# Expert FFN: regrouped per-block schedule on the tensor, scalar and vector queues

A Trainium2 kernel in raw Bass, reviewed for correctness before it was run.

## The reference

~~~python
import numpy as np
import jax
import jax.numpy as jnp
def _softmax(x, axis=-1):
    return jax.nn.softmax(x, axis=axis)
def _gelu(x):
    return jax.nn.gelu(x, approximate=True)
def _silu(x):
    return jax.nn.silu(x)
def _sigmoid(x):
    return jax.nn.sigmoid(x)
def _layernorm(x, axis=-1, eps=1e-05):
    m = jnp.mean(x, axis=axis, keepdims=True)
    v = jnp.var(x, axis=axis, keepdims=True)
    return (x - m) / jnp.sqrt(v + eps)
def _scatter_add(tgt, idx, src, axis=0):
    return tgt.at[idx].add(src)
def _segment_sum(src, seg, n):
    return jax.ops.segment_sum(src, seg, n)
kernel_name = 'mk_cond_seq_d1_seqx_r4_e78fef'
def setup_inputs(seed: int=0):
    np.random.seed(seed)
    _w = jnp.asarray
    def _rec_inputs():
        import jax
        import jax.numpy as jnp
        _rk = jax.random.key(seed)
        x = -0.0002928 + 1 * jax.random.normal(jax.random.fold_in(_rk, 1), (32, 64, 256), jnp.float32)
        _lenS = 64 - jax.random.randint(jax.random.fold_in(_rk, 7), (32,), 0, max(1, 64 // 4) + 1, jnp.int32)
        _lenS2 = 64 - jax.random.randint(jax.random.fold_in(_rk, 8), (32,), 0, max(1, 64 // 4) + 1, jnp.int32)
        itok_B_0_7 = jax.random.randint(jax.random.fold_in(_rk, 11), (32,), 0, 8, jnp.int32)
        return (x, itok_B_0_7)
    x, itok_B_0_7 = _rec_inputs()
    def _L0_cond_setup():
        import jax, jax.numpy as jnp
        import numpy as np
        E, H, I = (8, 256, 1024)
        B, S = (4, 256)
        LN_EPS = 1e-12
        key = jax.random.key(seed)
        ks = jax.random.split(key, 8)
        x = jax.random.normal(ks[0], (B, S, H), dtype=jnp.float32)
        expert_idx = jax.random.randint(ks[1], (B,), 0, E, dtype=jnp.int64)
        Wi = jax.random.normal(ks[2], (E, H, I), dtype=jnp.float32) * 0.02
        bi = jnp.zeros((E, I), dtype=jnp.float32)
        Wo = jax.random.normal(ks[3], (E, I, H), dtype=jnp.float32) * 0.02
        bo = jnp.zeros((E, H), dtype=jnp.float32)
        gamma = jnp.ones((E, H), dtype=jnp.float32)
        beta = jnp.zeros((E, H), dtype=jnp.float32)
        return {'input_tensor': x, 'expert_idx': expert_idx, 'Wi': Wi, 'bi': bi, 'Wo': Wo, 'bo': bo, 'gamma': gamma, 'beta': beta}
    _L0_cond_all = _L0_cond_setup()
    _L0_cond_in = {k: v for k, v in _L0_cond_all.items() if k in ('Wi', 'bi', 'Wo', 'bo', 'gamma', 'beta')}
    del _L0_cond_all
    return {'x': x, 'itok_B_0_7': itok_B_0_7, 'L0_cond_Wi': _L0_cond_in['Wi'], 'L0_cond_bi': _L0_cond_in['bi'], 'L0_cond_Wo': _L0_cond_in['Wo'], 'L0_cond_bo': _L0_cond_in['bo'], 'L0_cond_gamma': _L0_cond_in['gamma'], 'L0_cond_beta': _L0_cond_in['beta']}
def reference(x, itok_B_0_7, L0_cond_Wi, L0_cond_bi, L0_cond_Wo, L0_cond_bo, L0_cond_gamma, L0_cond_beta):
    import jax
    import jax.numpy as jnp
    def _L0_cond_ref(input_tensor, expert_idx, Wi, bi, Wo, bo, gamma, beta):
        import jax, jax.numpy as jnp
        import numpy as np
        E, H, I = (8, 256, 1024)
        B, S = (4, 256)
        LN_EPS = 1e-12
        Wi_b = Wi[expert_idx]
        bi_b = bi[expert_idx]
        Wo_b = Wo[expert_idx]
        bo_b = bo[expert_idx]
        g_b = gamma[expert_idx]
        be_b = beta[expert_idx]
        h = jax.nn.gelu(jnp.einsum('bsh,bhi->bsi', input_tensor, Wi_b) + bi_b[:, None, :], approximate=False)
        o = jnp.einsum('bsi,bih->bsh', h, Wo_b) + bo_b[:, None, :]
        r = o + input_tensor
        mu = jnp.mean(r, axis=-1, keepdims=True)
        var = jnp.mean(jnp.square(r - mu), axis=-1, keepdims=True)
        y = (r - mu) * jax.lax.rsqrt(var + LN_EPS)
        return y * g_b[:, None, :] + be_b[:, None, :]
    x = _L0_cond_ref(x, itok_B_0_7, L0_cond_Wi, L0_cond_bi, L0_cond_Wo, L0_cond_bo, L0_cond_gamma, L0_cond_beta)
    return x
_drawn_inputs = setup_inputs
def setup_inputs(seed=0):
    import zlib
    import numpy as np
    out = dict(_drawn_inputs(seed))
    spreads = {'L0_cond_bi': (0.0, 0.1),
     'L0_cond_bo': (0.0, 0.1),
     'L0_cond_gamma': (1.0, 0.2),
     'L0_cond_beta': (0.0, 0.1)}
    factors = {}
    for name, (base, spread) in spreads.items():
        noise = np.random.default_rng([zlib.crc32(name.encode()), seed]).standard_normal(out[name].shape)
        drawn = base * np.exp(spread * noise) if base else spread * noise
        out[name] = jnp.asarray(drawn.astype(out[name].dtype))
    for name, factor in factors.items():
        out[name] = (out[name] * factor).astype(out[name].dtype)
    return out
~~~

## The kernel before

This version passed the check below.

~~~python
from contextlib import ExitStack
import concourse.bass as bass
from concourse import mybir
FP32 = mybir.dt.float32
FP32R = mybir.dt.float32r
I32 = mybir.dt.int32
ALU = mybir.AluOpType
ACT = mybir.ActivationFunctionType
P = 128
LN_EPS = 1e-12
RAW_BANKS = ()
def expert_ffn(nc, xr, xt, idx, wi, wo, par, out):
    B = idx.shape[0]
    S, H = xr.shape[1:]
    E = wi.shape[0]
    IC = wo.shape[2] // H
    HC = H // P
    QUAD = 4
    N = QUAD * S
    MIN_BLOCKS = E
    MAX_BLOCKS = E + (B - 1) // QUAD
    SLOTS = QUAD * MAX_BLOCKS
    FIRST = QUAD * E
    LATER = SLOTS - FIRST
    ROWS = B + SLOTS
    BANKS = IC // 2
    SPLIT = [q for q in range(BANKS) if q not in RAW_BANKS]
    NS = len(SPLIT)
    SPLIT_CHUNKS = 2 * NS
    assert SPLIT == list(range(NS)) and NS >= 2
    WO_PIECES = [(0, IC // 2), (IC // 2, SPLIT_CHUNKS)]
    WARM_UP = (5, 4, 2)
    PIECE = 2048
    WI_RING, WO_RING, PAR_RING, XT_RING, X_RING = 3, 3, 4, 3, 6
    T_EXPERT, T_BLOCKS = SLOTS, SLOTS + MAX_BLOCKS - E
    T_ALL = T_BLOCKS + 1
    FAR = 1024.0
    ctx = ExitStack()
    with ctx:
        def sb(name, shape, dt=FP32):
            return ctx.enter_context(nc.sbuf_tensor(name, shape, dt))
        def pb(name, shape, dt=FP32):
            return ctx.enter_context(nc.psum_tensor(name, shape, dt))
        def sem(name):
            return ctx.enter_context(nc.semaphore(name))
        wi_in = sb("wi_in", [P, WI_RING, IC, HC, P])
        wi_hi = sb("wi_hi", [P, 2, IC, HC, P], FP32R)
        wi_lo = sb("wi_lo", [P, 2, IC, HC, P], FP32R)
        wo_in = sb("wo_in", [P, WO_RING, IC, H])
        wo_r = sb("wo_r", [P, 2, SPLIT_CHUNKS, 2, H], FP32R)
        params = sb("params", [P, PAR_RING, 3 * H + IC])
        xT_in = sb("xT_in", [P, XT_RING, QUAD, HC, S])
        xT_r = sb("xT_r", [P, 2, HC, 2, N], FP32R)
        xs = sb("xs", [P, X_RING, 2, H])
        h_hi = sb("h_hi", [P, 2, SPLIT_CHUNKS, N], FP32R)
        h_lo = sb("h_lo", [P, 2, SPLIT_CHUNKS, N], FP32R)
        h_first = sb("h_first", [P, IC, N])
        h_raw = sb("h_raw", [P, 2, max(1, IC - SPLIT_CHUNKS), N])
        r = sb("r", [P, 2, H])
        centred = sb("centred", [P, 2, H])
        stats = sb("stats", [P, 2, 6])
        meanvar = sb("meanvar", [P, 2, 2])
        total = sb("total", [P, 2])
        less_mean = sb("less_mean", [P, 2])
        squares = sb("squares", [P, H])
        deviation = sb("deviation", [P, 2])
        var_eps = sb("var_eps", [P, 2])
        minus_half = sb("minus_half", [P, 1])
        first_bias = sb("first_bias", [P, 2, IC])
        rstd = sb("rstd", [P, 2])
        warm = sb("warm", [P, P])
        gelu_of_any = sb("gelu_of_any", [P, 1])
        idx_i = sb("idx_i", [B, B + 1], I32)
        key = sb("key", [B, B + 1])
        same = sb("same", [B, B])
        after = sb("after", [B, B])
        before = sb("before", [B, B])
        ones = sb("ones", [B, P])
        rank = sb("rank", [B, 1])
        mine = sb("mine", [B, E, QUAD])
        placed = sb("placed", [B, SLOTS])
        fours = sb("fours", [B, MAX_BLOCKS - E])
        is_lead = sb("is_lead", [B, MAX_BLOCKS - E])
        lead = sb("lead", [B, 1])
        not_later = sb("not_later", [B, 1])
        shift = sb("shift", [B, 1])
        slot_of = sb("slot_of", [B, 1])
        leads_block = sb("leads_block", [B, MAX_BLOCKS - E])
        expert_iota = sb("expert_iota", [B, E, QUAD])
        place_iota = sb("place_iota", [B, E, QUAD])
        slot_iota = sb("slot_iota", [B, LATER])
        sample_less = sb("sample_less", [B, SLOTS])
        table_base = sb("table_base", [1, T_ALL])
        table = sb("table", [1, T_ALL], I32)
        row_base = sb("row_base", [P, SLOTS // 2])
        row_of = sb("row_of", [P, SLOTS // 2], I32)
        preact = pb("preact", [P, BANKS, 512])
        sums_ps = pb("sums_ps", [P, 2, 2, 512])
        tab_ps, later_ps = sums_ps[:, 1, 0, :], sums_ps[:, 1, 1, :]
        idx_loaded = sem("idx_loaded")
        wi_loaded = [sem(f"wi_loaded{i}") for i in range(WI_RING)]
        first_wi_loaded = [[sem(f"first_wi_loaded{t}_{i}") for i in range(2)] for t in range(2)]
        first_wo_loaded = [sem(f"first_wo_loaded{i}") for i in range(2)]
        first_bias_loaded = sem("first_bias_loaded")
        wo_loaded = [sem(f"wo_loaded{i}") for i in range(WO_RING)]
        par_loaded = [sem(f"par_loaded{i}") for i in range(PAR_RING)]
        xT_loaded = [sem(f"xT_loaded{i}") for i in range(XT_RING)]
        x_loaded = [sem(f"x_loaded{i}") for i in range(X_RING)]
        stored = [sem(f"stored{i}") for i in range(X_RING)]
        const_step = sem("const_step")
        fills_done = sem("fills_done")
        sort_step = sem("sort_step")
        ranked = sem("ranked")
        permuted = sem("permuted")
        samples_ready = sem("samples_ready")
        table_ready = sem("table_ready")
        spread = sem("spread")
        rows_ready = sem("rows_ready")
        wi_hi_done = sem("wi_hi_done")
        wi_lo_done = sem("wi_lo_done")
        wo_hi_done = sem("wo_hi_done")
        wo_lo_done = [sem(f"wo_lo_done{i}") for i in range(2)]
        x_hi_done = sem("x_hi_done")
        x_ready = sem("x_ready")
        preact_ready = sem("preact_ready")
        gelu_done = sem("gelu_done")
        h_hi_done = sem("h_hi_done")
        h_lo_done = sem("h_lo_done")
        sums_part = sem("sums_part")
        xs_ready = sem("xs_ready")
        sums_taken = sem("sums_taken")
        stats_done = sem("stats_done")
        mean_done = sem("mean_done")
        deviation_done = sem("deviation_done")
        var_ready = sem("var_ready")
        rstd_ready = sem("rstd_ready")
        centred_done = sem("centred_done")
        y_ready = sem("y_ready")
        block = ctx.enter_context(nc.Block())
        def wi_piece(piece):
            return piece * IC // 2, (piece + 1) * IC // 2
        def wi_count(t, piece):
            return 2 * (t - 1) + piece + 1
        def flat(tile, i, chunks):
            return tile[:, i, chunks[0]:chunks[1], :, :].rearrange("p c k n -> p (c k n)")
        def loads_of(t, ring):
            return 16 * (t // ring + 1)
        def entry(eng, at, hi, lo=0):
            return eng.value_load(table[0:1, at:at + 1], min_val=lo, max_val=hi)
        def samples(eng, t):
            at = QUAD * t
            return nc.values_load_multi_w_load_instructions(
                table[0:1, at:at + QUAD], engines=[eng.engine], min_val=0, max_val=ROWS - 1,
                skip_runtime_bounds_check_because="the sort places rows 0 to ROWS - 1")[1]
        def expert(eng, t):
            if t < E:
                return t
            at = T_EXPERT + t - E
            return nc.values_load(table[0:1, at:at + 1], engines=[eng.engine], min_val=0, max_val=E - 1,
                                  skip_runtime_bounds_check_because="the sort places experts 0 to E - 1")
        def row(which, t):
            return params[:, t % PAR_RING, which * H:(which + 1) * H]
        def x_got(t):
            return xT_in[:, t % XT_RING, :, :, :].rearrange("p j k s -> p k j s")
        def x_part(t, part):
            return xT_r[:, t % 2, :, part, :].rearrange("p k (j s) -> p k j s", j=QUAD)
        def slot(t, j):
            return xs[(j % 2) * S:(j % 2 + 1) * S, t % X_RING, j // 2, :]
        def load_wi(eng, t, e):
            if t == WI_RING:
                eng.wait_ge(preact_ready, BANKS)
            elif t > WI_RING:
                eng.wait_ge(wi_lo_done, wi_count(t - WI_RING, 1))
            eng.dma_start(flat(wi_in, t % WI_RING, (0, IC)),
                          wi[bass.ds(e, 1), :, :].rearrange("o p f -> (o p) f"), max_dma_last_dim=PIECE).then_inc(wi_loaded[t % WI_RING], 16)
        def load_wo(eng, t, e):
            if t > WO_RING:
                for piece in range(2):
                    eng.wait_ge(wo_lo_done[piece], t - WO_RING)
            if t == WO_RING or t > WO_RING and RAW_BANKS:
                eng.wait_ge(sums_part, 4 * (t - WO_RING) + 4)
            eng.dma_start(wo_in[:, t % WO_RING, :, :].rearrange("p c h -> p (c h)"),
                          wo[bass.ds(e, 1), :, :].rearrange("o p f -> (o p) f"), max_dma_last_dim=PIECE).then_inc(wo_loaded[t % WO_RING], 16)
        def load_params(eng, t, e):
            if t >= PAR_RING:
                eng.wait_ge(y_ready, 2 * (t - PAR_RING) + 2)
            eng.dma_start(params[:, t % PAR_RING, :],
                          par[bass.ds(e, 1), :, :].rearrange("o p f -> (o p) f"), max_dma_last_dim=PIECE).then_inc(par_loaded[t % PAR_RING], 16)
        def load_xT(eng, t, slots=range(QUAD)):
            if t == XT_RING:
                eng.wait_ge(preact_ready, BANKS)
            elif t > XT_RING:
                eng.wait_ge(x_ready, t - XT_RING)
            rows = samples(eng, t)
            for j in slots:
                eng.dma_start(xT_in[:, t % XT_RING, j, :, :].rearrange("p k s -> p (k s)"),
                              xt[bass.ds(rows[j], 1), :, :].rearrange("o p f -> (o p) f")).then_inc(
                                  xT_loaded[t % XT_RING], 16)
        def rows_of(t, tile):
            return bass.IndirectOffsetOnAxis(ap=row_of[:, 2 * t + tile:2 * t + tile + 1], axis=0)
        def load_x(pool, t):
            if t >= X_RING:
                pool.wait_ge(stored[t % X_RING], 4 * loads_of(t - X_RING, X_RING))
            for tile in range(2):
                pool.indirect_dma_start(xs[:, t % X_RING, tile, :], None, xr.rearrange("o s h -> (o s) h"),
                                        rows_of(t, tile)).then_inc(x_loaded[t % X_RING], 16)
        def store(eng, t, slots):
            rows = samples(eng, t)
            for j in slots:
                eng.wait_ge(y_ready, 2 * t + j // 2 + 1)
                eng.dma_start(out[bass.ds(rows[j], 1), :, :].rearrange("o s h -> (o s) h"), slot(t, j)).then_inc(
                    stored[t % X_RING], 16)
        def from_block(eng, n, t, iteration, end, jump_first=False):
            if t == MAX_BLOCKS:
                end(t)
            elif t == MIN_BLOCKS or jump_first:
                with eng.If(n > t):
                    iteration(t, t + 1)
                    from_block(eng, n, t + 1, iteration, end, jump_first)
                    eng.nop()
                with eng.Else():
                    end(t)
                    eng.nop()
            else:
                with eng.If(n < t + 1):
                    end(t)
                    eng.nop()
                with eng.Else():
                    iteration(t, t + 1)
                    from_block(eng, n, t + 1, iteration, end, jump_first)
                    eng.nop()
        def with_next(eng, n, t, iteration, end):
            if t + 1 == MAX_BLOCKS:
                iteration(t, False)
                end(t + 1)
            elif t + 1 == MIN_BLOCKS:
                with eng.If(n > t + 1):
                    iteration(t, True)
                    with_next(eng, n, t + 1, iteration, end)
                    eng.nop()
                with eng.Else():
                    iteration(t, False)
                    end(t + 1)
                    eng.nop()
            else:
                with eng.If(n < t + 2):
                    iteration(t, False)
                    end(t + 1)
                    eng.nop()
                with eng.Else():
                    iteration(t, True)
                    with_next(eng, n, t + 1, iteration, end)
                    eng.nop()
        @block.sync
        def _(sp):
            sp.wait_ge(idx_loaded, 16)
            sp.dma_start(first_bias[:, :, :], par[0:2, :, 3 * H:3 * H + IC].rearrange("e p c -> p e c")).then_inc(first_bias_loaded, 16)
            sp.wait_ge(samples_ready, 1)
            load_xT(sp, 0, (0, 1))
            load_xT(sp, 1)
            sp.wait_ge(first_wo_loaded[0], 16)
            load_wi(sp, 2, 2)
            load_xT(sp, 2)
            load_wo(sp, 1, 1)
            load_params(sp, 0, 0)
            load_params(sp, 1, 1)
            load_params(sp, 2, 2)
            load_wo(sp, 2, 2)
            def iteration(t, ahead):
                if ahead:
                    e = expert(sp, t + 2)
                    load_wi(sp, t + 2, e)
                    load_xT(sp, t + 2)
                    load_params(sp, t + 2, e)
                if t >= 2:
                    store(sp, t - 2, (2, 3))
                if t >= 1:
                    store(sp, t - 1, (0, 1))
                if ahead:
                    load_wo(sp, t + 2, e)
            def end(t):
                iteration(t - 2, False)
                iteration(t - 1, False)
                store(sp, t - 2, (2, 3))
                store(sp, t - 1, (0, 1, 2))
                for i in range(X_RING):
                    sp.wait_ge(stored[i], 4 * 16 * len(range(i, t, X_RING)))
            sp.wait_ge(table_ready, 1)
            n = entry(sp, T_BLOCKS, MAX_BLOCKS, MIN_BLOCKS)
            for t in range(1, MIN_BLOCKS - 2):
                iteration(t, True)
            from_block(sp, n, MIN_BLOCKS, lambda t, _: iteration(t - 2, True), end, jump_first=True)
        @block.gpsimd
        def _(pool):
            def iota(tile, pattern, base, channel_multiplier=0):
                nc.gpsimd.iota(tile, pattern, base=base, channel_multiplier=channel_multiplier,
                               allow_small_or_imprecise_dtypes=True).then_inc(const_step, 1)
            pool.wait_ge(fills_done, 1)
            nc.gpsimd.affine_select(out=before[:, :], in_=ones[:, 0:B], compare_op=ALU.is_gt, fill=0.0, base=0,
                                    pattern=[[-1, B]], channel_multiplier=1).then_inc(const_step, 1)
            iota(expert_iota[:, :, :], [[1, E], [0, QUAD]], 0)
            iota(sample_less[:, :], [[-1, SLOTS]], -B, 1)
            iota(place_iota[:, :, :], [[0, E], [1, QUAD]], 0)
            iota(table_base[:, 0:SLOTS], [[1, SLOTS]], B)
            iota(fours[:, :], [[QUAD, MAX_BLOCKS - E]], QUAD)
            iota(slot_iota[:, :], [[1, LATER]], FIRST)
            pool.wait_ge(const_step, 7)
            for half in range(2):
                iota(row_base[half * S:(half + 1) * S, :], [[2 * S, SLOTS // 2]], (B + half) * S, 1)
            def residual(t):
                pool.wait_ge(x_loaded[t % X_RING], 2 * loads_of(t, X_RING))
                pool.wait_ge(par_loaded[t % PAR_RING], loads_of(t, PAR_RING))
                for tile in range(2):
                    nc.gpsimd.tensor_tensor(xs[:, t % X_RING, tile, :], xs[:, t % X_RING, tile, :], row(0, t),
                                            ALU.add).then_inc(xs_ready, 1)
            def root(t, tile, last=False):
                at = 2 * t + tile + 1
                if not last:
                    pool.wait_ge(deviation_done, at)
                    nc.gpsimd.tensor_scalar(var_eps[:, tile:tile + 1], deviation[:, tile:tile + 1], 1.0 / H, LN_EPS,
                                            ALU.mult, ALU.add).then_inc(var_ready, 1)
                pool.wait_ge(var_ready, at)
                nc.gpsimd.tensor_tensor(rstd[:, tile:tile + 1], var_eps[:, tile:tile + 1], minus_half[:, :],
                                        ALU.pow).then_inc(rstd_ready, 1)
            def iteration(t, ahead, has=True):
                if t >= 3:
                    root(t - 2, 1)
                if has:
                    residual(t)
                if t >= 1:
                    root(t - 1, 0)
                if t == 1:
                    root(0, 1)
                if ahead:
                    load_x(pool, t + 2)
            def end(t):
                iteration(t - 2, False)
                iteration(t - 1, False)
                iteration(t, False, has=False)
                root(t - 1, 1, last=True)
            pool.wait_ge(fills_done, 3)
            pool.wait_ge(table_ready, 1)
            n = entry(pool, T_BLOCKS, MAX_BLOCKS, MIN_BLOCKS)
            pool.wait_ge(rows_ready, 2)
            load_x(pool, 0)
            pool.wait_ge(wi_loaded[2], 16)
            load_x(pool, 1)
            for t in range(MIN_BLOCKS - 2):
                iteration(t, True)
            from_block(pool, n, MIN_BLOCKS, lambda t, _: iteration(t - 2, True), end)
        @block.scalar
        def _(act):
            def load_first_wi(t):
                half = IC // 2 * HC * P
                for i in range(2):
                    a, z = wi_piece(i)
                    act.dma_start(flat(wi_in, t, (a, z)), wi[t, :, i * half:(i + 1) * half],
                                  max_dma_last_dim=PIECE).then_inc(first_wi_loaded[t][i], 16)
            act.dma_start(idx_i[:, :], idx).then_inc(idx_loaded, 16)
            load_first_wi(0)
            act.wait_ge(fills_done, 3)
            nc.scalar.activation(gelu_of_any[:, :], minus_half[:, :], ACT.Gelu)
            act.wait_ge(samples_ready, 1)
            load_xT(act, 0, (2, 3))
            for i, (a, z) in enumerate([(0, IC // 2), (IC // 2, IC)]):
                act.dma_start(wo_in[:, 0, a:z, :].rearrange("p c h -> p (c h)"), wo[0, :, a * H:z * H],
                              max_dma_last_dim=PIECE).then_inc(first_wo_loaded[i], 16)
            load_first_wi(1)
            act.wait_ge(table_ready, 1)
            n = entry(act, T_BLOCKS, MAX_BLOCKS, MIN_BLOCKS)
            def wi_high(t, piece):
                if t == 1:
                    act.wait_ge(first_wi_loaded[t][piece], 16)
                else:
                    act.wait_ge(wi_loaded[t % WI_RING], loads_of(t, WI_RING) - (16 if t % WI_RING < 2 else 0))
                if t >= 3:
                    act.wait_ge(preact_ready, BANKS * (t - 2) + BANKS)
                nc.scalar.activation(flat(wi_hi, t % 2, wi_piece(piece)), flat(wi_in, t % WI_RING, wi_piece(piece)),
                                     ACT.Copy).then_inc(wi_hi_done, 1)
            def x_high(t):
                act.wait_ge(xT_loaded[t % XT_RING], 4 * loads_of(t, XT_RING))
                if t >= 3:
                    act.wait_ge(preact_ready, BANKS * (t - 2) + BANKS)
                nc.scalar.activation(x_part(t, 0), x_got(t), ACT.Copy).then_inc(x_hi_done, 1)
            def wo_high(t, piece):
                a, b = WO_PIECES[piece]
                act.wait_ge(wo_loaded[t % WO_RING], loads_of(t, WO_RING) - (16 if t % WO_RING == 0 else 0))
                if t >= 2:
                    act.wait_ge(sums_part, 4 * (t - 2) + 4)
                nc.scalar.activation(wo_r[:, t % 2, a:b, 0, :], wo_in[:, t % WO_RING, a:b, :],
                                     ACT.Copy).then_inc(wo_hi_done, 1)
            def gelu(t, q):
                act.wait_ge(preact_ready, BANKS * t + q + 1)
                if q == 0 and t < 2:
                    act.wait_ge(first_bias_loaded, 16)
                elif q == 0:
                    act.wait_ge(par_loaded[t % PAR_RING], loads_of(t, PAR_RING))
                if q == NS and t >= 2:
                    act.wait_ge(sums_part, 4 * (t - 2) + 4)
                bias = first_bias[:, t, :] if t < 2 else params[:, t % PAR_RING, 3 * H:3 * H + IC]
                for c in (2 * q, 2 * q + 1):
                    pre = preact[:, q, (c % 2) * N:(c % 2 + 1) * N]
                    to = h_first[:, c, :] if t == 0 else pre if q < NS else h_raw[:, t % 2, c - SPLIT_CHUNKS, :]
                    done = nc.scalar.activation(to, pre, ACT.Gelu, bias=bias[:, c:c + 1])
                done.then_inc(gelu_done, 1)
            def h_high(t, q):
                if q >= NS:
                    return
                act.wait_ge(gelu_done, BANKS * t + q + 1)
                if t >= 2:
                    act.wait_ge(sums_part, 4 * (t - 2) + 4)
                nc.scalar.activation(h_hi[:, t % 2, 2 * q:2 * q + 2, :].rearrange("p c n -> p (c n)"), preact[:, q, :],
                                     ACT.Copy).then_inc(h_hi_done, 1)
            def deviations(t, tile):
                at = 2 * t + tile + 1
                act.wait_ge(mean_done, at)
                act.wait_ge(deviation_done, at - 1)
                nc.scalar.activation(squares[:, :], r[:, tile, :], ACT.Square, bias=less_mean[:, tile:tile + 1],
                                     accum_out=deviation[:, tile:tile + 1]).then_inc(deviation_done, 1)
            def iteration(t, has_next):
                if t == 1:
                    wi_high(2, 0)
                    x_high(2)
                    wi_high(2, 1)
                    wo_high(1, 0)
                    wo_high(1, 1)
                    gelu(1, 0)
                    h_high(1, 0)
                    gelu(1, 1)
                    h_high(1, 1)
                    gelu(1, 2)
                    h_high(1, 2)
                    deviations(0, 0)
                    deviations(0, 1)
                    gelu(1, 3)
                    h_high(1, 3)
                    return
                if has_next:
                    wi_high(t + 1, 0)
                if t >= 3:
                    deviations(t - 2, 1)
                gelu(t, 0)
                h_high(t, 0)
                if has_next:
                    x_high(t + 1)
                wo_high(t, 0)
                gelu(t, 1)
                h_high(t, 1)
                if has_next:
                    wi_high(t + 1, 1)
                if t >= 1:
                    deviations(t - 1, 0)
                gelu(t, 2)
                h_high(t, 2)
                wo_high(t, 1)
                gelu(t, 3)
                h_high(t, 3)
            def end(t):
                deviations(t - 2, 1)
                deviations(t - 1, 0)
                store(act, t - 1, (3,))
            for q in range(BANKS):
                gelu(0, q)
            wi_high(1, 0)
            x_high(1)
            wi_high(1, 1)
            for t in range(1, MIN_BLOCKS - 1):
                iteration(t, True)
            with_next(act, n, MIN_BLOCKS - 1, iteration, end)
        @block.vector
        def _(dve):
            steps = [0]
            def chain(ins):
                steps[0] += 1
                ins.then_inc(sort_step, 1)
                dve.wait_ge(sort_step, steps[0])
            nc.vector.memset(ones[:, :], 1.0).then_inc(fills_done, 1)
            nc.vector.memset(warm[:, :], 1.0).then_inc(fills_done, 1)
            nc.vector.memset(minus_half[:, :], -0.5).then_inc(fills_done, 1)
            nc.vector.memset(table_base[:, T_EXPERT:T_BLOCKS], 0.0).then_inc(fills_done, 1)
            nc.vector.memset(table_base[:, T_BLOCKS:T_ALL], float(E)).then_inc(fills_done, 1)
            dve.wait_ge(idx_loaded, 16)
            chain(nc.vector.tensor_copy(key[:, :], idx_i[:, :]))
            own = key[:, B:B + 1]
            dve.wait_ge(const_step, 4)
            nc.vector.scalar_tensor_tensor(same[:, :], key[:, 0:B], own, before[:, :], ALU.is_equal, ALU.mult,
                                           accum_out=rank[:, :])
            chain(nc.vector.scalar_tensor_tensor(mine[:, :, :], expert_iota[:, :, :], own,
                                                 sample_less[:, 0:FIRST].rearrange("b (e r) -> b e r", r=QUAD),
                                                 ALU.is_equal, ALU.mult))
            chain(nc.vector.scalar_tensor_tensor(placed[:, 0:FIRST].rearrange("b (e r) -> b e r", r=QUAD),
                                                 place_iota[:, :, :], rank[:, 0:1], mine[:, :, :], ALU.is_equal, ALU.mult))
            dve.wait_ge(const_step, 7)
            nc.vector.tensor_scalar(is_lead[:, :], fours[:, :], rank[:, 0:1], None, ALU.is_equal, ALU.add,
                                    accum_out=lead[:, :])
            chain(nc.vector.tensor_scalar(after[:, :], key[:, 0:B], own, None, ALU.is_gt))
            dve.wait_ge(permuted, 1)
            nc.vector.tensor_tensor(table[:, 0:FIRST], tab_ps[0:1, 0:FIRST], table_base[:, 0:FIRST], ALU.add).then_inc(
                samples_ready, 1)
            chain(nc.vector.tensor_scalar(not_later[:, :], rank[:, :], float(QUAD), -FAR, ALU.is_lt, ALU.mult))
            chain(nc.vector.scalar_tensor_tensor(shift[:, :], rank[:, :], float(FIRST - QUAD), not_later[:, :], ALU.add,
                                                 ALU.add))
            dve.wait_ge(ranked, 1)
            chain(nc.vector.scalar_tensor_tensor(slot_of[:, :], later_ps[0:B, 0:1], float(QUAD), shift[:, :], ALU.mult,
                                                 ALU.add))
            nc.vector.scalar_tensor_tensor(placed[:, FIRST:SLOTS], slot_iota[:, :], slot_of[:, 0:1],
                                           sample_less[:, FIRST:SLOTS], ALU.is_equal, ALU.mult)
            chain(nc.vector.tensor_scalar(leads_block[:, :], slot_iota[:, :].rearrange("b (t s) -> b s t", s=QUAD)[:, 0, :],
                                          slot_of[:, 0:1], None, ALU.is_equal))
            dve.wait_ge(permuted, 2)
            nc.vector.tensor_tensor(table[:, FIRST:T_ALL], later_ps[0:1, FIRST:T_ALL], table_base[:, FIRST:T_ALL],
                                    ALU.add).then_inc(table_ready, 1)
            dve.wait_ge(const_step, 9)
            dve.wait_ge(spread, 1)
            for half in range(2):
                rows = slice(half * S, (half + 1) * S)
                nc.vector.scalar_tensor_tensor(row_of[rows, :], tab_ps[rows, 256:256 + SLOTS].rearrange(
                    "p (t h) -> p h t", h=2)[:, half, :], float(S), row_base[rows, :], ALU.mult, ALU.add).then_inc(rows_ready, 1)
            dve.wait_ge(table_ready, 1)
            n = entry(dve, T_BLOCKS, MAX_BLOCKS, MIN_BLOCKS)
            def wi_low(t, piece):
                dve.wait_ge(wi_hi_done, wi_count(t, piece))
                nc.vector.tensor_tensor(flat(wi_lo, t % 2, wi_piece(piece)), flat(wi_in, t % WI_RING, wi_piece(piece)),
                                        flat(wi_hi, t % 2, wi_piece(piece)).bitcast(FP32), ALU.subtract).then_inc(wi_lo_done, 1)
            def wo_low(t, piece):
                a, b = WO_PIECES[piece]
                dve.wait_ge(wo_hi_done, 2 * (t - 1) + piece + 1)
                nc.vector.tensor_tensor(wo_r[:, t % 2, a:b, 1, :], wo_in[:, t % WO_RING, a:b, :],
                                        wo_r[:, t % 2, a:b, 0, :].bitcast(FP32), ALU.subtract).then_inc(wo_lo_done[piece], 1)
            def x_low(t):
                dve.wait_ge(x_hi_done, t)
                nc.vector.tensor_tensor(x_part(t, 1), x_got(t), x_part(t, 0).bitcast(FP32), ALU.subtract).then_inc(x_ready, 1)
            def h_low(t, q):
                if q >= NS:
                    return
                dve.wait_ge(h_hi_done, NS * (t - 1) + q + 1)
                hi, lo = (x[:, t % 2, 2 * q:2 * q + 2, :].rearrange("p c n -> p (c n)") for x in (h_hi, h_lo))
                nc.vector.tensor_tensor(lo, preact[:, q, :], hi.bitcast(FP32), ALU.subtract).then_inc(h_lo_done, 1)
            def centre(t, tile):
                at = 2 * t + tile + 1
                dve.wait_ge(xs_ready, at)
                dve.wait_ge(sums_part, 4 * t + 2 * tile + 2)
                nc.vector.scalar_tensor_tensor(r[:, tile, :], sums_ps[:, t % 2, tile, 0:H], 1.0, xs[:, t % X_RING, tile, :],
                                               ALU.mult, ALU.add, accum_out=total[:, tile:tile + 1]).then_inc(sums_taken, 1)
                dve.wait_ge(sums_taken, at)
                nc.vector.tensor_scalar(less_mean[:, tile:tile + 1], total[:, tile:tile + 1], -1.0 / H, None,
                                        ALU.mult).then_inc(mean_done, 1)
                dve.wait_ge(mean_done, at)
                nc.vector.scalar_tensor_tensor(centred[:, tile, :], r[:, tile, :], less_mean[:, tile:tile + 1], row(1, t),
                                               ALU.add, ALU.mult).then_inc(centred_done, 1)
            def centre_last(t, tile):
                at = 2 * t + tile + 1
                dve.wait_ge(xs_ready, at)
                dve.wait_ge(sums_part, 4 * t + 2 * tile + 2)
                nc.vector.tensor_tensor(r[:, tile, :], sums_ps[:, t % 2, tile, 0:H], xs[:, t % X_RING, tile, :],
                                        ALU.add).then_inc(sums_taken, 1)
                dve.wait_ge(sums_taken, at)
                nc.vector.bn_stats(stats[:, tile, :], r[:, tile, :]).then_inc(stats_done, 1)
                dve.wait_ge(stats_done, 1)
                nc.vector.bn_aggr(meanvar[:, tile, :], stats[:, tile, :]).then_inc(mean_done, 1)
                dve.wait_ge(mean_done, at)
                nc.vector.tensor_scalar(var_eps[:, tile:tile + 1], meanvar[:, tile, 1:2], LN_EPS, None,
                                        ALU.add).then_inc(var_ready, 1)
                nc.vector.scalar_tensor_tensor(centred[:, tile, :], r[:, tile, :], meanvar[:, tile, 0:1], row(1, t),
                                               ALU.subtract, ALU.mult).then_inc(centred_done, 1)
            def finish(t, tile):
                at = 2 * t + tile + 1
                dve.wait_ge(centred_done, at)
                dve.wait_ge(rstd_ready, at)
                nc.vector.scalar_tensor_tensor(xs[:, t % X_RING, tile, :], centred[:, tile, :], rstd[:, tile:tile + 1],
                                               row(2, t), ALU.mult, ALU.add).then_inc(y_ready, 1)
            def iteration(t, has_next, has=True):
                if t == 1:
                    wi_low(2, 0)
                    x_low(2)
                    wi_low(2, 1)
                    wo_low(1, 0)
                    wo_low(1, 1)
                    h_low(1, 0)
                    h_low(1, 1)
                    centre(0, 0)
                    centre(0, 1)
                    h_low(1, 2)
                    return
                if t == 2:
                    h_low(1, 3)
                    wi_low(3, 0)
                    finish(0, 0)
                elif not has:
                    centre(t - 2, 1)
                else:
                    centre(t - 2, 1)
                    h_low(t - 1, 3)
                    wo_low(t - 1, 1)
                    if has_next:
                        wi_low(t + 1, 0)
                if has:
                    h_low(t, 0)
                finish(t - 2, 1)
                if has_next:
                    x_low(t + 1)
                centre(t - 1, 0)
                if has:
                    h_low(t, 1)
                if has_next:
                    wi_low(t + 1, 1)
                if has:
                    wo_low(t, 0)
                    h_low(t, 2)
                if has and not has_next:
                    wo_low(t, 1)
                    h_low(t, 3)
                finish(t - 1, 0)
            def end(t):
                iteration(t, False, has=False)
                centre_last(t - 1, 1)
                finish(t - 1, 1)
            wi_low(1, 0)
            x_low(1)
            wi_low(1, 1)
            for t in range(1, MIN_BLOCKS - 1):
                iteration(t, True)
            with_next(dve, n, MIN_BLOCKS - 1, iteration, end)
        @block.tensor
        def _(pe):
            def warm_up(count):
                for _ in range(count):
                    nc.tensor.matmul(preact[:, 0, 0:P], warm[:, :], warm[:, :], start=True, stop=True)
            pe.wait_ge(fills_done, 2)
            warm_up(WARM_UP[0])
            one = ones[:, 0:1]
            pe.wait_ge(sort_step, 3)
            nc.tensor.matmul(tab_ps[0:1, 0:FIRST], one, placed[:, 0:FIRST], start=True, stop=True).then_inc(permuted, 1)
            pe.wait_ge(sort_step, 4)
            nc.tensor.matmul(later_ps[0:B, 0:1], after[:, :], lead[:, :], start=True, stop=True).then_inc(ranked, 1)
            warm_up(WARM_UP[1])
            pe.wait_ge(sort_step, 8)
            nc.tensor.matmul(later_ps[0:1, FIRST:SLOTS], one, placed[:, FIRST:SLOTS], start=True, stop=True)
            nc.tensor.matmul(later_ps[0:1, T_EXPERT:T_BLOCKS], key[:, B:B + 1], leads_block[:, :], start=True, stop=True)
            nc.tensor.matmul(later_ps[0:1, T_BLOCKS:T_ALL], lead[:, :], one, start=True, stop=True).then_inc(permuted, 1)
            pe.wait_ge(samples_ready, 1)
            nc.tensor.matmul(tab_ps[:, 256:256 + SLOTS], ones[:, :], placed[:, :], start=True, stop=True).then_inc(spread, 1)
            warm_up(WARM_UP[2])
            def add_both_parts(columns, weight, parts, stop):
                nc.tensor.matmul(columns, weight, parts[:, 0, :], start=False, stop=False)
                return nc.tensor.matmul(columns, weight, parts[:, 1, :], start=False, stop=stop)
            def first_product(t, q):
                if q == 0:
                    if t == 0:
                        pe.wait_ge(xT_loaded[0], 16 * QUAD)
                    else:
                        pe.wait_ge(x_ready, t)
                if t >= 1:
                    if q < NS and t >= 2:
                        pe.wait_ge(h_lo_done, NS * (t - 2) + q + 1)
                    else:
                        pe.wait_ge(gelu_done, BANKS * (t - 1) + q + 1)
                piece, first_bank_of_piece = q // (BANKS // 2), q % (BANKS // 2) == 0
                if first_bank_of_piece and t == 0:
                    pe.wait_ge(first_wi_loaded[0][piece], 16)
                elif first_bank_of_piece:
                    pe.wait_ge(wi_lo_done, wi_count(t, piece))
                for c in (2 * q, 2 * q + 1):
                    columns = preact[:, q, (c % 2) * N:(c % 2 + 1) * N]
                    for k in range(HC):
                        if t == 0:
                            last = nc.tensor.matmul(columns.rearrange("p (j s) -> p j s", j=QUAD), wi_in[:, 0, c, k, :],
                                                    xT_in[:, 0, :, k, :], start=(k == 0), stop=(k == HC - 1))
                            continue
                        nc.tensor.matmul(columns, wi_lo[:, t % 2, c, k, :], xT_r[:, t % 2, k, 0, :], start=(k == 0),
                                         stop=False)
                        last = add_both_parts(columns, wi_hi[:, t % 2, c, k, :], xT_r[:, t % 2, k, :, :], k == HC - 1)
                last.then_inc(preact_ready, 1)
            def second_product(t, part):
                tile, half = part // 2, part % 2
                if half == 0 and t == 1:
                    pe.wait_ge(rows_ready, 2)
                elif half == 0 and t >= 2:
                    pe.wait_ge(sums_taken, 2 * (t - 2) + tile + 1)
                tokens = slice(tile * P, (tile + 1) * P)
                columns = sums_ps[:, t % 2, tile, 0:H]
                for c in range(half * IC // 2, (half + 1) * IC // 2):
                    if c % 2 == 0 and tile == 0:
                        if c < SPLIT_CHUNKS and t >= 1:
                            pe.wait_ge(h_lo_done, NS * (t - 1) + c // 2 + 1)
                        else:
                            pe.wait_ge(gelu_done, BANKS * t + c // 2 + 1)
                    for piece, (first, _) in enumerate(WO_PIECES):
                        if c == first and tile == 0 and t == 0:
                            pe.wait_ge(first_wo_loaded[piece], 16)
                        elif c == first and tile == 0:
                            pe.wait_ge(wo_lo_done[piece], t)
                    if t == 0:
                        last = nc.tensor.matmul(columns, h_first[:, c, tokens], wo_in[:, 0, c, :], start=(c == 0),
                                                stop=(c == IC - 1))
                        continue
                    if c >= SPLIT_CHUNKS:
                        last = nc.tensor.matmul(columns, h_raw[:, t % 2, c - SPLIT_CHUNKS, tokens],
                                                wo_in[:, t % WO_RING, c, :], start=False, stop=(c == IC - 1))
                        continue
                    nc.tensor.matmul(columns, h_lo[:, t % 2, c, tokens], wo_r[:, t % 2, c, 0, :], start=(c == 0), stop=False)
                    last = add_both_parts(columns, h_hi[:, t % 2, c, tokens], wo_r[:, t % 2, c, :, :], c == IC - 1)
                last.then_inc(sums_part, 1)
            def iteration(t, _):
                for q in range(4):
                    first_product(t, q)
                    second_product(t - 1, q)
            def end(t):
                for part in range(4):
                    second_product(t - 1, part)
            for q in range(BANKS):
                first_product(0, q)
            for part in range(4):
                second_product(0, part)
            for q in range(BANKS):
                first_product(1, q)
            pe.wait_ge(table_ready, 1)
            n = entry(pe, T_BLOCKS, MAX_BLOCKS, MIN_BLOCKS)
            for t in range(2, MIN_BLOCKS):
                iteration(t, True)
            from_block(pe, n, MIN_BLOCKS, iteration, end)
def kernel(x, itok_B_0_7, L0_cond_Wi, L0_cond_bi, L0_cond_Wo, L0_cond_bo, L0_cond_gamma, L0_cond_beta):
    import numpy as np
    import concourse.bacc as bacc
    from concourse.bass_utils import run_bass_kernel_spmd
    x, Wi, bi, Wo, bo, gamma, beta = (np.asarray(a) for a in (
        x, L0_cond_Wi, L0_cond_bi, L0_cond_Wo, L0_cond_bo, L0_cond_gamma, L0_cond_beta))
    B, S, H = x.shape
    E, _, I = Wi.shape
    HC, IC = H // P, I // P
    slots = 4 * (E + (B - 1) // 4)
    experts = np.asarray(itok_B_0_7)
    rows = np.concatenate([x, np.zeros((slots, S, H), x.dtype)])
    bias = np.broadcast_to(np.concatenate([bo, gamma, beta], 1)[:, None, :], (E, P, 3 * H))
    arrays = {
        "x_rows": rows,
        "x_columns": rows.reshape(B + slots, S, HC, P).transpose(0, 3, 2, 1).reshape(B + slots, P, HC * S),
        "experts": np.concatenate([np.broadcast_to(experts, (B, B)), experts[:, None]], 1),
        "w_in": Wi.reshape(E, HC, P, IC, P).transpose(0, 2, 3, 1, 4).reshape(E, P, IC * HC * P),
        "w_out": Wo.reshape(E, IC, P, H).transpose(0, 2, 1, 3).reshape(E, P, IC * H),
        "vectors": np.concatenate([bias, bi.reshape(E, IC, P).transpose(0, 2, 1)], 2),
    }
    arrays = {name: np.ascontiguousarray(a) for name, a in arrays.items()}
    nc = bacc.Bacc("TRN2", target_bir_lowering=False, num_devices=1)
    args = [nc.dram_tensor(name, a.shape, mybir.dt.from_np(a.dtype), kind="ExternalInput").ap()
            for name, a in arrays.items()]
    y = nc.dram_tensor("y_rows", rows.shape, FP32, kind="ExternalOutput").ap()
    expert_ffn(nc, *args, y)
    result = run_bass_kernel_spmd(nc, [arrays], core_ids=[0])
    return result.results[0]["y_rows"][:B]
~~~

## The change

The steady-state iteration is regrouped so that the tensor queue runs all four banks of block t's first product and then all four parts of block t-1's second product, instead of alternating them. The scalar queue follows with the four gelu and high-part steps back to back, then prepares the next block's operands and takes the layer-norm deviation. The vector queue runs its low-part subtractions in the same order and moves `finish(t - 2, 0)` into the following iteration. The aim is longer unbroken runs of matmuls and fewer waits between queues.

~~~diff
--- before.py
+++ after.py
@@ -438,24 +438,17 @@
                 if has_next:
                     wi_high(t + 1, 0)
                 if t >= 3:
                     deviations(t - 2, 1)
-                gelu(t, 0)
-                h_high(t, 0)
+                for q in range(BANKS):
+                    gelu(t, q)
+                    h_high(t, q)
                 if has_next:
                     x_high(t + 1)
+                    wi_high(t + 1, 1)
                 wo_high(t, 0)
-                gelu(t, 1)
-                h_high(t, 1)
-                if has_next:
-                    wi_high(t + 1, 1)
-                if t >= 1:
-                    deviations(t - 1, 0)
-                gelu(t, 2)
-                h_high(t, 2)
+                deviations(t - 1, 0)
                 wo_high(t, 1)
-                gelu(t, 3)
-                h_high(t, 3)
             def end(t):
                 deviations(t - 2, 1)
                 deviations(t - 1, 0)
                 store(act, t - 1, (3,))
@@ -583,37 +576,33 @@
                     h_low(1, 2)
                     return
                 if t == 2:
                     h_low(1, 3)
-                    wi_low(3, 0)
-                    finish(0, 0)
-                elif not has:
-                    centre(t - 2, 1)
                 else:
                     centre(t - 2, 1)
-                    h_low(t - 1, 3)
-                    wo_low(t - 1, 1)
-                    if has_next:
-                        wi_low(t + 1, 0)
+                if has_next:
+                    wi_low(t + 1, 0)
+                finish(t - 2, 0)
                 if has:
                     h_low(t, 0)
+                    if t >= 3:
+                        wo_low(t - 1, 1)
+                    h_low(t, 1)
                 finish(t - 2, 1)
+                if has:
+                    h_low(t, 2)
+                    h_low(t, 3)
                 if has_next:
                     x_low(t + 1)
-                centre(t - 1, 0)
-                if has:
-                    h_low(t, 1)
-                if has_next:
                     wi_low(t + 1, 1)
                 if has:
                     wo_low(t, 0)
-                    h_low(t, 2)
-                if has and not has_next:
-                    wo_low(t, 1)
-                    h_low(t, 3)
-                finish(t - 1, 0)
+                    if not has_next:
+                        wo_low(t, 1)
+                centre(t - 1, 0)
             def end(t):
                 iteration(t, False, has=False)
+                finish(t - 1, 0)
                 centre_last(t - 1, 1)
                 finish(t - 1, 1)
             wi_low(1, 0)
             x_low(1)
@@ -701,11 +690,12 @@
                     nc.tensor.matmul(columns, h_lo[:, t % 2, c, tokens], wo_r[:, t % 2, c, 0, :], start=(c == 0), stop=False)
                     last = add_both_parts(columns, h_hi[:, t % 2, c, tokens], wo_r[:, t % 2, c, :, :], c == IC - 1)
                 last.then_inc(sums_part, 1)
             def iteration(t, _):
-                for q in range(4):
+                for q in range(BANKS):
                     first_product(t, q)
-                    second_product(t - 1, q)
+                for part in range(4):
+                    second_product(t - 1, part)
             def end(t):
                 for part in range(4):
                     second_product(t - 1, part)
             for q in range(BANKS):
~~~

## The check

The check is the build for the chip, then a run in the instruction-level simulator with its race detector on. The run must end, and the outputs must be finite and agree with the reference within bounds. The ways it can end:

A. it passes
B. a data race: two accesses to the same memory (SBUF, PSUM or DRAM) that nothing orders, a PSUM bank conflict among them
C. a semaphore race: a wait that different increments can meet, or an increment or clear that is not ordered with a wait and can change what the wait sees
D. deadlock or hang: instructions wait on each other for ever, whether the build finds the cycle, the simulator stops, or the run times out
E. NaN or inf turns up in an output or on the way
F. wrong values: finite, but they differ from the reference by more than the check allows
G. a read of memory that was never written or still holds another tile's data, or an access out of bounds
H. the build refuses the kernel: no space, an operand or instruction that the hardware rules do not allow, or a check of the builder such as low-precision accumulation
I. the chip stops the program with an error

## The review, before the run

Constants: E=8, BANKS=NS=4, and blocks n from 8 to 15. The semaphores are hand-written and only the order within three queues moved, so the main risk is a cycle of waits. Next come the two-deep buffers whose reuse leaned on the old order.

**Buffers and PSUM banks**
- `preact` bank q: `first_product(t, q)` waits `h_lo_done >= NS*(t-2)+q+1`, so `h_low(t-1, q)` has finished, and with it gelu and `h_high`. No two engines access a bank at the same time, which the Trainium skill's PSUM page requires. Safe.
- `sums_ps[t%2, tile]`: `second_product` waits `sums_taken >= 2*(t-2)+tile+1`. `centre(t-2, 1)` now opens DVE iteration t, before PE needs it in iteration t+1. Safe.
- `wi_hi`/`wi_lo` and `xT_r` slots wait on `preact_ready` of block t-2. `h_hi`, `h_lo` and `wo_r` wait on `sums_part >= 4*(t-2)+4`. Safe.
- `r`, `less_mean`, `deviation`, `centred` and `rstd` have one slot per tile. `centre(t-1, 0)` comes after `finish(t-2, 0)` in the same iteration. That finish waits `rstd_ready`, hence on the ACT read of `r`. Tile 1: `centre(t-2, 1)` follows `finish(t-3, 1)` of the previous iteration. Safe.
- `y_ready` still counts (0,0), (0,1), (1,0) and so on, so the waits in `store` and `load_params` keep their meaning. SP's `store(u-1, (0,1))` now waits one DVE iteration longer. The `load_wi(u+2)` that this iteration needs is issued before it, so there is no cycle.
- `var_ready` has two producers. `end` runs `finish(t - 1, 0)` before `centre_last`, so Pool's increment still comes first.

**Ordinary trips (`has_next` true)**
DVE `wo_low(t, 0)` needs only `wo_high(t, 0)`, which ACT runs before `deviations(t-1, 0)`. `wo_low(t-1, 1)` is deferred to the next iteration, after `centre(t-1, 0)`. PE's `second_product(t-1, 1)` needs `wo_lo_done[1] >= t-1`, which the deferred call supplies. These trips advance.

**Last trip, t = n-1 (`has_next` false)**
This is the place that deserves the least trust. ACT runs:

`wo_high(t, 0)` / `deviations(t - 1, 0)` / `wo_high(t, 1)`

DVE runs:

`wo_low(t, 0)` / `if not has_next: wo_low(t, 1)` / `centre(t - 1, 0)`

With n = 8 and t = 7:
- `wo_low(7, 1)` waits `wo_hi_done >= 2*6+1+1 = 14`. Two increments per block from block 1 make the 14th `wo_high(7, 1)`.
- ACT reaches `wo_high(7, 1)` only after `deviations(6, 0)`, which waits `mean_done >= 2*6+0+1 = 13`.
- Before `centre(6, 0)`, DVE has made 12 increments: blocks 0 to 5, two tiles each, ending with `centre(5, 1)` at the head of iteration 7. The 13th comes from `centre(6, 0)`.
- `centre(6, 0)` stands after `wo_low(7, 1)` in DVE's in-order queue.

DVE therefore holds 12 and wants 14 from ACT, while ACT has given 13 and wants 13 from DVE. No other engine increments either semaphore. The cycle does not depend on timing or data. `with_next` ends every path, n = 8 to 15, with `iteration(t, False)`, and the `t == 1` early return is never the last trip.

The old order escaped this. DVE ran `centre(t - 1, 0)` before `wo_low(t, 1)`, and ACT ran `deviations(t - 1, 0)` in mid-iteration. Here PE would also stall at `second_product(n-1, 1)` on `wo_lo_done[1]`, and SP would stall on `y_ready`.

**Build, numerics and reads**
No shape, dtype, allocation or arithmetic changes. `wo_low(1, 1)` still runs in iteration 1, and the `t >= 3` guard avoids repeating it. No read of unwritten memory and no earlier race was found on the trips before the stall.

Chances: A 2%, B 2%, C 1%, D 93%, E 0.5%, F 0.5%, G 0.5%, H 0.4%, I 0.1%.

Forecast: D

## The result

The version deadlocked.

~~~text
DeadlockException: Deadlock detected!
simulate(): machine quiescent with 48 timeline(s) still parked — deadlock:
  core 0 I-2477: parked on SemWait { wait: SyncWait { sync_type: semaphore, id: 158, ant_name: Some("deviation_done"), wait_mode: sem_ge_imm, wait_value: Some(15), wait_reg: None }, receive_overhead_ns: 35 }
  core 0 I-2479: parked on DeviceAcquire { device: Engine { engine: Pool, component: WAIT_STAGE }, role: OTHER, parts: DeviceParts { mask: 65535, mode: 0 } }
  core 0 I-2481: parked on DeviceAcquire { device: Engine { engine: Pool, component: WAIT_STAGE }, role: OTHER, parts: DeviceParts { mask: 65535, mode: 0 } }
  core 0 I-2483: parked on DeviceAcquire { device: Engine { engine: Pool, component: WAIT_STAGE }, role: OTHER, parts: DeviceParts { mask: 65535, mode: 0 } }
  core 0 I-2485: parked on DeviceAcquire { device: Engine { engine: Pool, component: WAIT_STAGE }, role: OTHER, parts: DeviceParts { mask: 65535, mode: 0 } }
  core 0 I-2487: parked on DeviceAcquire { device: Engine { engine: Pool, component: WAIT_STAGE }, role: OTHER, parts: DeviceParts { mask: 65535, mode: 0 } }
  core 0 I-2489: parked on DeviceAcquire { device: Engine { engine: Pool, component: WAIT_STAGE }, role: OTHER, parts: DeviceParts { mask: 65535, mode: 0 } }
  core 0 I-2491: parked on DeviceAcquire { device: Engine { engine: Pool, component: WAIT_STAGE }, role: OTHER, parts: DeviceParts { mask: 65535, mode: 0 } }
  core 0 I-3286: parked on SemWait { wait: SyncWait { sync_type: semaphore, id: 157, ant_name: Some("mean_done"), wait_mode: sem_ge_imm, wait_value: Some(15), wait_reg: None }, receive_overhead_ns: 4 }
  core 0 I-4367: parked on SemWait { wait: SyncWait { sync_type: semaphore, id: 144, ant_name: Some("wo_hi_done"), wait_mode: sem_ge_imm, wait_value: Some(16), wait_reg: None }, receive_overhead_ns: 7 }
  core 0 I-4369: parked on DeviceAcquire { device: Engine { engine: DVE, component: WAIT_STAGE }, role: OTHER, parts: DeviceParts { mask: 65535, mode: 0 } }
  core 0 I-6096: parked on DeviceAcquire { device: Engine { engine: PE, component: WAIT_STAGE }, role: OTHER, parts: DeviceParts { mask: 65535, mode: 0 } }
  core 0 I-6096: parked on SemWait { wait: SyncWait { sync_type: semaphore, id: 146, ant_name: Some("wo_lo_done1"), wait_mode: sem_ge_imm, wait_value: Some(8), wait_reg: None }, receive_overhead_ns: 29 }
  core 0 I-6097: parked on DeviceAcquire { device: Engine { engine: PE, component: WAIT_STAGE }, role: OTHER, parts: DeviceParts { mask: 65535, mode: 0 } }
[cut]
~~~

## The repair

A later version passed the same check. Against the failing version:

~~~diff
--- before.py
+++ after.py
@@ -446,8 +446,8 @@
                     x_high(t + 1)
                     wi_high(t + 1, 1)
                 wo_high(t, 0)
+                wo_high(t, 1)
                 deviations(t - 1, 0)
-                wo_high(t, 1)
             def end(t):
                 deviations(t - 2, 1)
                 deviations(t - 1, 0)
~~~

## Why

The vector and scalar queues hold each other on the last block. The fault lies in where the change put two calls relative to each other.

**Order on the vector queue, last trip** (`has` true, `has_next` false). `wo_low(t, 0)` comes first, then `if not has_next:` / `wo_low(t, 1)`, then `centre(t - 1, 0)`.

**Order on the scalar queue.** `wo_high(t, 0)` comes first, then `deviations(t - 1, 0)`, then `wo_high(t, 1)`.

**The cycle.** `wo_low(t, 1)` waits for an increment that `wo_high(t, 1)` makes. That call stands behind `deviations(t - 1, 0)`. The latter waits for the `mean_done` increment of `centre(t - 1, 0)`, which stands behind `wo_low(t, 1)`.

**Arithmetic against the message.**
- `wo_hi_done` at 16 is `2 * (t - 1) + piece + 1` with t = 8 and piece 1, so the vector queue is at `wo_low(8, 1)`. Blocks 1 to 7 give 14 increments and `wo_high(8, 0)` gives the 15th. `wo_high(8, 1)` would give the 16th.
- `mean_done` at 15 is `2 * t + tile + 1` with t = 7 and tile 0, so the scalar queue is at `deviations(7, 0)`. `centre` for blocks 0 to 6 gives 14 increments. `centre(7, 0)` would give the 15th.

The deferred `wo_low(t - 1, 1)` of a trip 9 would also wait for 16, but it comes after `centre(7, 0)`, which would already have raised `mean_done` to 15. The stuck call is therefore the `not has_next` one in trip 8, and this run had nine blocks. Trip 7 was then an ordinary trip, and it went through.

**The other parked lines are victims.**
- `wo_lo_done1` at 8 is the tensor queue in `second_product(8, 1)`, waiting for `wo_low(8, 1)`. It has passed `second_product(7, ...)`, so the matmul sums for `centre(7, 0)` were already there, and the Pool queue at `root(7, 0)` has passed `residual(7)`, which gives the `xs_ready` count it needs. Only its place in the queue kept it from running.
- `deviation_done` at 15 is the Pool queue in `root(7, 0)`, waiting for `deviations(7, 0)`.

**What made it new.** The version before also ran `deviations(t - 1, 0)` ahead of `wo_high(t, 1)`. It was safe because its vector queue ran `centre(t - 1, 0)` before `wo_low(t, 1)`. The change moved `centre(t - 1, 0)` to the end of the trip and left the scalar order of those two calls as it was.

**The repair.** It moves `wo_high(t, 1)` ahead of `deviations(t - 1, 0)` and changes nothing else. `wo_high(t, 1)` waits for the same `wo_loaded` and `sums_part` values as `wo_high(t, 0)`, so the move adds no new wait. The 16th `wo_hi_done` now depends on nothing behind `wo_low(8, 1)`. The vector queue reaches `centre(7, 0)`, and `deviations(7, 0)` is then met. This breaks the cycle rather than hiding it from the check, and the repaired version passed. The tensor regrouping, the consecutive gelu steps and the later `finish(t - 2, 0)` stay in the passing version, so they are not by themselves the fault.

Keeping the scalar order and moving `centre(t - 1, 0)` before `wo_low(t, 1)` on the vector queue should also break the cycle (not run).

**Not settled.** The runs shown do not exercise every block count. By the code, each count from 8 to 15 ends in the same kind of trip and would stall alike, but only the nine-block stall is seen here. The list of parked timelines is cut, so the sync queue's state is not shown.

## On a chip

It would hang on a chip too: the two waits in code order can never both be met, whatever the timing. This rests on the kernel's code and on the Trainium skill, whose PSUM page says the ScalarE and VectorE queues are strict FIFO and whose page on debugging hangs lists an unsatisfiable set of semaphore waits as a cause of a kernel hang; no chip run is shown.

## The review in hindsight

The review was right in both the letter and the cause. The deciding step was to treat the last trip apart from the ordinary ones and write the two queues side by side: "`wo_low(t, 0)` / `if not has_next: wo_low(t, 1)` / `centre(t - 1, 0)`" against "`wo_high(t, 0)` / `deviations(t - 1, 0)` / `wo_high(t, 1)`". It then counted both semaphores up to the stall.

It worked the case n = 8, t = 7, with waits of 14 and 13. The run stopped at 16 and 15, which is the same formula at n = 9, t = 8. The review's statement that every path ends in `iteration(t, False)` covers this.

Its side prediction that the tensor queue would stall at `second_product(n-1, 1)` on `wo_lo_done[1]` matches the `wo_lo_done1` line at 8. It did not name the Pool queue's wait on `deviation_done`, which is a consequence and not a cause. Its sentence on ordinary trips has an index slip: the deferred `wo_low(t-1, 1)` runs in trip t after `centre(t-2, 0)` of the trip before and ahead of `centre(t-1, 0)`. Its conclusion that these trips advance stands. Its prediction for the sync queue cannot be checked against the cut list.

## What to carry to other kernels

When calls are reordered on several in-order queues, write the new orders side by side and, for each wait, find the call that gives its last increment and everything standing ahead of that call. Do this separately for the last trip: here ordinary trips deferred `wo_low(t, 1)` past `centre(t - 1, 0)`, while the last trip ran it ahead, and only the last trip stalled. An order left unchanged on one queue can become half of a cycle when its partner moves on another. Before a call is moved ahead as a repair, check that its own waits do not depend on what it passes; here those of `wo_high(t, 1)` were already met after `wo_high(t, 0)`.
